# Filler matrix products on the tensor engine between routing, lane filling and the first expert step

A Trainium2 kernel in raw Bass, reviewed for correctness before it was run.

## The reference

~~~python
import numpy as np
import jax
import jax.numpy as jnp
def _softmax(x, axis=-1):
    return jax.nn.softmax(x, axis=axis)
def _gelu(x):
    return jax.nn.gelu(x, approximate=True)
def _silu(x):
    return jax.nn.silu(x)
def _sigmoid(x):
    return jax.nn.sigmoid(x)
def _layernorm(x, axis=-1, eps=1e-05):
    m = jnp.mean(x, axis=axis, keepdims=True)
    v = jnp.var(x, axis=axis, keepdims=True)
    return (x - m) / jnp.sqrt(v + eps)
def _scatter_add(tgt, idx, src, axis=0):
    return tgt.at[idx].add(src)
def _segment_sum(src, seg, n):
    return jax.ops.segment_sum(src, seg, n)
kernel_name = 'mk_xattn_ffn_d1_seqx_r4_57d4df'
def setup_inputs(seed: int=0):
    np.random.seed(seed)
    _w = jnp.asarray
    def _rec_inputs():
        import jax
        import jax.numpy as jnp
        _rk = jax.random.key(seed)
        x = 7.22e-05 + 1 * jax.random.normal(jax.random.fold_in(_rk, 1), (16, 112, 256), jnp.float32)
        _lenS = 112 - jax.random.randint(jax.random.fold_in(_rk, 7), (16,), 0, max(1, 112 // 4) + 1, jnp.int32)
        _lenS2 = 375 - jax.random.randint(jax.random.fold_in(_rk, 8), (16,), 0, max(1, 375 // 4) + 1, jnp.int32)
        _ctx_1024P = jax.random.normal(jax.random.fold_in(_rk, 11), (16, 16, 256), jnp.float32)
        _ctx_1024c = jax.random.dirichlet(jax.random.fold_in(_rk, 511), 0.3 * jnp.ones((16,), jnp.float32), (16, 375))
        _ctx_1024t = jnp.einsum('bsk,bkd->bsd', _ctx_1024c, _ctx_1024P)
        _ctx_1024t = _ctx_1024t * jax.lax.rsqrt(jnp.mean(jnp.square(_ctx_1024t)) + 1e-12) * 0.953939
        ctx_1024 = 4.13588e-05 + 0.999923 * (_ctx_1024t + 0.3 * jax.random.normal(jax.random.fold_in(_rk, 611), (16, 375, 256), jnp.float32))
        _validS = jnp.arange(112)[None, :] < _lenS[:, None]
        _validS2 = jnp.arange(375)[None, :] < _lenS2[:, None]
        _causal = jnp.tril(jnp.ones((112, 112), dtype=bool))
        mask_BxS2_ik0 = jnp.where(jnp.broadcast_to(_validS2[:, :], (16, 375)), 0, 1).astype(jnp.int32)
        return (x, ctx_1024, mask_BxS2_ik0)
    x, ctx_1024, mask_BxS2_ik0 = _rec_inputs()
    def _L0_xattn_setup():
        import jax, jax.numpy as jnp
        import numpy as np
        import math
        H = 16
        D_MODEL = 256
        D_K = D_MODEL // H
        B, S = (4, 512)
        NEG = -1000000000.0
        def _split_heads(x):
            b, s, _ = x.shape
            return x.reshape(b, s, H, D_K).transpose(0, 2, 1, 3)
        key = jax.random.key(seed)
        ks = jax.random.split(key, 13)
        scale = 1.0 / math.sqrt(D_MODEL)
        inp = {'query': jax.random.normal(ks[0], (B, S, D_MODEL), jnp.float32), 'key': jax.random.normal(ks[1], (B, S, D_MODEL), jnp.float32), 'value': jax.random.normal(ks[2], (B, S, D_MODEL), jnp.float32), 'mask': jax.random.randint(ks[3], (B, S), 0, 2, jnp.int32), 'Wq': jax.random.normal(ks[4], (D_MODEL, D_MODEL), jnp.float32) * scale, 'bq': jax.random.normal(ks[5], (D_MODEL,), jnp.float32) * scale, 'Wk': jax.random.normal(ks[6], (D_MODEL, D_MODEL), jnp.float32) * scale, 'bk': jax.random.normal(ks[7], (D_MODEL,), jnp.float32) * scale, 'Wv': jax.random.normal(ks[8], (D_MODEL, D_MODEL), jnp.float32) * scale, 'bv': jax.random.normal(ks[9], (D_MODEL,), jnp.float32) * scale, 'Wo': jax.random.normal(ks[10], (D_MODEL, D_MODEL), jnp.float32) * scale, 'bo': jax.random.normal(ks[11], (D_MODEL,), jnp.float32) * scale}
        return inp
    _L0_xattn_all = _L0_xattn_setup()
    _L0_xattn_in = {k: v for k, v in _L0_xattn_all.items() if k in ('Wq', 'bq', 'Wk', 'bk', 'Wv', 'bv', 'Wo', 'bo')}
    del _L0_xattn_all
    def _L0_ffn_setup():
        import jax, jax.numpy as jnp
        import numpy as np
        EPS = 1e-09
        key = jax.random.key(seed)
        k0, k1, k2, k3 = jax.random.split(key, 4)
        B, S, H, F, E = (4, 512, 256, 512, 8)
        return {'hidden_states': jax.random.normal(k0, (B, S, H), dtype=jnp.float32), 'router_w': jax.random.normal(k1, (H, E), dtype=jnp.float32) * 0.02, 'w1': jax.random.normal(k2, (E, H, F), dtype=jnp.float32) * 0.02, 'w2': jax.random.normal(k3, (E, F, H), dtype=jnp.float32) * 0.02}
    _L0_ffn_all = _L0_ffn_setup()
    _L0_ffn_in = {k: v for k, v in _L0_ffn_all.items() if k in ('router_w', 'w1', 'w2')}
    del _L0_ffn_all
    return {'x': x, 'ctx_1024': ctx_1024, 'mask_BxS2_ik0': mask_BxS2_ik0, 'L0_xattn_Wq': _L0_xattn_in['Wq'], 'L0_xattn_bq': _L0_xattn_in['bq'], 'L0_xattn_Wk': _L0_xattn_in['Wk'], 'L0_xattn_bk': _L0_xattn_in['bk'], 'L0_xattn_Wv': _L0_xattn_in['Wv'], 'L0_xattn_bv': _L0_xattn_in['bv'], 'L0_xattn_Wo': _L0_xattn_in['Wo'], 'L0_xattn_bo': _L0_xattn_in['bo'], 'L0_ffn_router_w': _L0_ffn_in['router_w'], 'L0_ffn_w1': _L0_ffn_in['w1'], 'L0_ffn_w2': _L0_ffn_in['w2']}
def reference(x, ctx_1024, mask_BxS2_ik0, L0_xattn_Wq, L0_xattn_bq, L0_xattn_Wk, L0_xattn_bk, L0_xattn_Wv, L0_xattn_bv, L0_xattn_Wo, L0_xattn_bo, L0_ffn_router_w, L0_ffn_w1, L0_ffn_w2):
    import jax
    import jax.numpy as jnp
    def _L0_xattn_ref(query, key, value, mask, Wq, bq, Wk, bk, Wv, bv, Wo, bo):
        import jax, jax.numpy as jnp
        import numpy as np
        import math
        H = 16
        D_MODEL = 256
        D_K = D_MODEL // H
        B, S = (4, 512)
        NEG = -1000000000.0
        def _split_heads(x):
            b, s, _ = x.shape
            return x.reshape(b, s, H, D_K).transpose(0, 2, 1, 3)
        q = _split_heads(query @ Wq.T + bq)
        k = _split_heads(key @ Wk.T + bk)
        v = _split_heads(value @ Wv.T + bv)
        scores = jnp.einsum('bhqd,bhkd->bhqk', q, k) / math.sqrt(D_K)
        m = mask[:, None, None, :]
        scores = jnp.where(m == 0, NEG, scores)
        p = jax.nn.softmax(scores, axis=-1)
        out = jnp.einsum('bhqk,bhkd->bhqd', p, v)
        out = out.transpose(0, 2, 1, 3).reshape(query.shape[0], -1, D_MODEL)
        return out @ Wo.T + bo
    def _L0_ffn_ref(hidden_states, router_w, w1, w2):
        import jax, jax.numpy as jnp
        import numpy as np
        EPS = 1e-09
        TOP_K = 2
        orig_shape = hidden_states.shape
        H = orig_shape[-1]
        E = router_w.shape[-1]
        flat = hidden_states.reshape(-1, H)
        T = flat.shape[0]
        gate_logits = flat @ router_w
        gate_probs = jax.nn.softmax(gate_logits, axis=-1)
        topk_w, topk_idx = jax.lax.top_k(gate_probs, TOP_K)
        topk_w = topk_w / jnp.clip(topk_w.sum(-1, keepdims=True), EPS)
        cw = jnp.zeros((T, E), dtype=flat.dtype).at[jnp.arange(T)[:, None], topk_idx].add(topk_w)
        h = jax.nn.silu(jnp.einsum('td,edf->etf', flat, w1))
        y = jnp.einsum('etf,efd->etd', h, w2)
        out = jnp.einsum('etd,te->td', y, cw)
        return out.reshape(orig_shape)
    x = x + _L0_xattn_ref(_layernorm(x, axis=-1), ctx_1024, ctx_1024, mask_BxS2_ik0, L0_xattn_Wq, L0_xattn_bq, L0_xattn_Wk, L0_xattn_bk, L0_xattn_Wv, L0_xattn_bv, L0_xattn_Wo, L0_xattn_bo)
    x = x + _L0_ffn_ref(_layernorm(x, axis=-1), L0_ffn_router_w, L0_ffn_w1, L0_ffn_w2)
    return x
_drawn_inputs = setup_inputs
def setup_inputs(seed=0):
    import zlib
    import numpy as np
    out = dict(_drawn_inputs(seed))
    spreads = {}
    factors = {'L0_xattn_bq': 3.8, 'L0_xattn_bk': 8.0}
    for name, (base, spread) in spreads.items():
        noise = np.random.default_rng([zlib.crc32(name.encode()), seed]).standard_normal(out[name].shape)
        drawn = base * np.exp(spread * noise) if base else spread * noise
        out[name] = jnp.asarray(drawn.astype(out[name].dtype))
    for name, factor in factors.items():
        out[name] = (out[name] * factor).astype(out[name].dtype)
    return out
~~~

## The kernel before

This version passed the check below.

Parts that the change does not touch are left out, as marked.

~~~python
from contextlib import ExitStack
import concourse.bass as bass
from concourse import mybir
F32 = mybir.dt.float32
F32R = mybir.dt.float32r
I32 = mybir.dt.int32
U8 = mybir.dt.uint8
ALU = mybir.AluOpType
ACT = mybir.ActivationFunctionType
AX = mybir.AxisListType
P = 128
B, S, D = 16, 112, 256
C = 375
CP = C + 1
H, DK = 16, 16
E, F = 8, 512
KD = D // P
KF = F // P
KT = 3
CT = C // KT
PAIRS = H // 2
QUADS = H // 4
T = B * S
NT = T // P
GB = 4
NG = B // GB
SG = GB * S
TG = 2 * P
NTG = T // TG
TOP = 2
STEPS = T * TOP // TG + E - 1
NB = 2 * STEPS
NEG = -1.0e9
NEG_HI = -1000079360.0
NEG_LO = NEG - NEG_HI
LN_EPS = 1e-5
SMALLEST = 1.1754944e-38
GATE_EPS = 1e-9
PARTS = 3
HALF = H // 2
R_MASK, R_MAX, ROWS = 96, 98, 100
RINGS = 3
VC = 32
MAGIC = 0x5f3759df
BK_ST, BK_MAX, BK_KV, BK_OUT = 0, 3, 5, 7
BK_AT = BK_MAX + 1
BK_T, BK_Y = 6, 4
BK_LAST_Y = 2
UNITS = ((0, 2), (2, 2), (4, 2), (6, 2), (8, 2), (10, 2), (12, 1), (13, 1))
XN_RINGS = 6
POOL_ADDS = (0, 3)
BK_PROJ = (5, 6, 5, 6, 5, 6, 4, 0)
BK_FLAT = (3, 5, 3, 5, 1, 2, 3, 5)
BK_RANK, BK_LATE, BK_PLACED, BK_TOKEN = 4, 6, 7, 0
EARLY_NT = 8
POOL_LANES = (11, 3)
REACH = T // P
ER = E * REACH
N_FILLS = 8
def ctx_home(n):
    return n if n < 2 else (0, 2, 1)[(n - 2) % 3]
def tiles_of(u):
    return slice(UNITS[u][0], UNITS[u][0] + UNITS[u][1])
def last_batch(u):
    return (P * tiles_of(u).stop - 1) // S
def lanes_of(part):
    tiles = (range(EARLY_NT), range(EARLY_NT, NT))[part]
    return [(c, n) for c in range(TOP) for n in tiles]
def dve_adds(g):
    return (2 * g,) if g in POOL_ADDS else (2 * g, 2 * g + 1)
def adds_to(g):
    return sum(len(dve_adds(k)) for k in range(g + 1))
class Batch:
    def __init__(self, i, off):
        self.i, self.off = i, off
        self.par, self.turn, self.n = off % 2, i + off // 2, 2 * i + off
        self.ring, self.lap = off % RINGS, off // RINGS
    def after(self, k):
        return Batch(self.i, self.off + k)
def xattn_moe_kernel(nc, x_rows, x_tiles, ctx_t, mask, wq_t, wk_t, wv_t, wo_t, bq, bk, bv, bo,
                     router_w, w1, w2, out):
    ctx = ExitStack()
    with ctx:
        def sem(name):
            return ctx.enter_context(nc.semaphore(name))
        base = (nc.sbuf_base + 63) // 64 * 64
        cursor = {"at": base, "top": base}
        def sb(name, shape, dt=F32):
            size = 1 if dt == U8 else 4
            for n in shape[1:]:
                size *= n
            off = cursor["at"]
            cursor["at"] += (size + 63) // 64 * 64
            cursor["top"] = max(cursor["top"], cursor["at"])
            return nc.alloc_sbuf_tensor_at(name, shape, dt, offset=off)
        ident = sb("ident", [P, P])
        hidden_at = cursor["at"]
        th = sb("attn_t_hi", [P, KD, T], F32R)
        tl = sb("attn_t_lo", [P, KD, T], F32R)
        hidden_end = cursor["at"]
        expert_odd_at = cursor["at"]
        wh = sb("attn_w_hi", [P, 4, KD, D], F32R)
        wl = sb("attn_w_lo", [P, 4, KD, D], F32R)
        expert_odd_end = cursor["at"]
        rw_raw = sb("router_raw", [P, KD, E])
        rw = sb("router_parts", [P, KD, 2 * E], F32R)
        reach = sb("reach", [1, E], F32R)
        bo_b = sb("bo_b", [P, D])
        bq_c = sb("bq_c", [P, KD])
        bk_c = sb("bk_c", [P, KD])
        bv_c = sb("bv_c", [P, KD])
        stats = sb("stats", [P, B, 6])
        moments = sb("moments", [P, B, 2])
        std = sb("std", [P, B])
        rstd = sb("rstd", [P, B])
        pos = sb("gate_pos", [P, NT, E])
        eps_c = sb("eps_c", [P, 1])
        n_numbers = P + TOP * NT + E + NB + E + NB
        numbers_i = sb("numbers_i", [P, n_numbers], I32)
        numbers = sb("numbers", [P, n_numbers])
        number_at = [0]
        def number_cols(n):
            number_at[0] += n
            return slice(number_at[0] - n, number_at[0])
        place_at, slot_at, reach_at, block_at, past_at, spare_at = (number_cols(n) for n in (P, TOP * NT, E, NB, E, NB))
        place_no = numbers[:, place_at]
        slot_no = numbers[:, slot_at].rearrange("p (c n) -> p c n", c=TOP)
        expert_reach, block_less_lane, lane_past = numbers[:, reach_at], numbers[:, block_at], numbers[:, past_at]
        spare_no = numbers[:, spare_at]
        rows_at = cursor["at"]
        w_raw0 = sb("w1_raw0", [P, KD, F]), sb("w2_raw0", [P, KF, D])
        wraw = [w_raw0[0][:, 0:2, 0:256], w_raw0[0][:, 0:2, 256:512],
                w_raw0[1][:, 0:2, :], w_raw0[1][:, 2:4, :]]
        shared = cursor["at"]
        xh = [sb(f"x_t_hi{p}", [P, KD, SG], F32R) for p in range(2)]
        xl = [sb(f"x_t_lo{p}", [P, KD, SG], F32R) for p in range(2)]
        q_end = cursor["at"]
        def expert_buffers(p):
            return (sb(f"w1_hi{p}", [P, KD, F], F32R), sb(f"w1_lo{p}", [P, KD, F], F32R),
                    sb(f"w2_hi{p}", [P, KF, D], F32R), sb(f"w2_lo{p}", [P, KF, D], F32R))
        cursor["at"] = shared
        x2 = sb("x2", [P, NT, D])
        assert cursor["at"] <= q_end, "x2 lies where the transposed rows were"
        cursor["at"] = q_end
        attn_start = cursor["at"]
        expert_even = expert_buffers(0)
        late_start, cursor["at"] = cursor["at"], attn_start
        placed = sb("placed", [P, TOP, NT, ER], F32R)
        assert cursor["at"] <= attn_start + 6 * KD * CP * 4, "lanes lie where the context's parts were"
        cursor["at"] = attn_start
        c_raw = [sb(f"ctx_raw{p}", [P, KD, CP]) for p in range(2)]
        ch = [sb(f"ctx_hi{p}", [P, KD, CP], F32R) for p in range(2)]
        cl = [sb(f"ctx_lo{p}", [P, KD, CP], F32R) for p in range(2)]
        kf = sb("k_f32", [P, KD, CP])
        kh = sb("k_hi", [P, KD, CP], F32R)
        kl = sb("k_lo", [P, KD, CP], F32R)
        ks = [sb(f"k_stack{p}", [P, HALF, CP], F32R) for p in range(RINGS - 1)]
        qs = [sb(f"q_stack{p}", [P, HALF, 2 * S], F32R) for p in range(RINGS - 1)]
        vx = [sb(f"v_wide{p}", [CT, KT, H, VC]) for p in range(2)]
        pf_at = cursor["at"]
        pf = [sb(f"probs{p}", [CT, KT, 4 * S]) for p in range(2)]
        pf_end, cursor["at"] = cursor["at"], pf_at
        m_all = sb("mask_all", [B, CP], I32)
        keep_all = sb("keep_all", [B, CP], U8)
        m_rows = sb("mask_rows", [B, 4, CP], F32R)
        masked = sb("masked", [B, CP])
        assert cursor["at"] <= pf_end, "the masks lie where the probabilities come"
        cursor["at"] = pf_end
        ot = sb("out_t", [P, QUADS * S])
        neg_max = sb("neg_max", [S, H])
        mx = sb("max_rows", [H, 2, S], F32R)
        rsum = sb("rsum", [S, H])
        ah = sb("attn_rows", [S, D])
        xr_at = cursor["at"]
        xr = sb("x_rows_sb", [S, B, D])
        qh = [sb(f"q_hi{p}", [P, KD, SG], F32R) for p in range(2)]
        ql = [sb(f"q_lo{p}", [P, KD, SG], F32R) for p in range(2)]
        q_f32_at = cursor["at"]
        qf = sb("q_f32", [P, KD, SG])
        queries_end, cursor["at"] = cursor["at"], xr_at
        first_queries = 4 * (B * D + 2 * KD * SG)
        ks.append(sb(f"k_stack{RINGS - 1}", [P, HALF, CP], F32R))
        qs.append(sb(f"q_stack{RINGS - 1}", [P, HALF, 2 * S], F32R))
        last_ring_end = cursor["at"]
        assert cursor["at"] <= xr_at + 4 * (B * D + KD * SG), "the last ring lies where x and the first q_hi were"
        cursor["at"] = third_ctx_at = xr_at + first_queries
        ch.append(sb("ctx_hi2", [P, KD, CP], F32R))
        cl.append(sb("ctx_lo2", [P, KD, CP], F32R))
        third_ctx_end = cursor["at"]
        assert cursor["at"] <= queries_end, "the third context lies where the queries' low parts were"
        cursor["at"] = queries_end
        keep = sb("keep", [P, B, CP], U8)
        cursor["at"] = late_start
        w1_all = sb("w1_all", [P, E, KD * F])
        w2_all = sb("w2_all", [P, E, KF * D])
        weights_end, cursor["at"] = cursor["at"], rows_at
        rows = [sb(f"rows{p}", [P, 2, D]) for p in range(RINGS)]
        step_no = sb("step_no", [1, STEPS, E])
        passed = sb("passed", [1, STEPS, E])
        lane_blocks = sb("lane_blocks", [P, E])
        assert cursor["at"] <= shared, "the gathered rows lie where the first raw weights were"
        cursor["at"] = rows_at
        xn2 = [sb(f"xn2_{p}", [P, 2, D]) for p in range(RINGS)]
        cursor["at"] = hidden_at
        ahead = sb("ahead", [P, max(EARLY_NT, NT - EARLY_NT), E, E])
        order = sb("order", [P, NT, E])
        cursor["at"] = hidden_at
        hf = [sb(f"h_f32{p}", [P, KF, TG]) for p in range(2)]
        hh = [sb(f"h_hi{p}", [P, KF, TG], F32R) for p in range(2)]
        hl = [sb(f"h_lo{p}", [P, KF, TG], F32R) for p in range(2)]
        assert cursor["at"] <= hidden_end, "the hidden rows lie where the transposed attention was"
        cursor["at"] = late_start
        y_back = sb("y_back", [P, NT, TOP, D])
        assert cursor["at"] <= weights_end, "the outputs come back where the experts' raw weights were"
        cursor["at"] = weights_end
        yo = [sb(f"y_out{p}", [P, 2, D]) for p in range(2)]
        assert cursor["at"] <= xr_at, "the outputs lie where the probabilities were"
        cursor["at"] = xr_at
        xn2 += [sb(f"xn2_{p}", [P, 2, D]) for p in range(RINGS, XN_RINGS)]
        cursor["at"] = xr_at
        is_place = sb("is_place", [P, TOP, NT, P], F32R)
        assert cursor["at"] <= last_ring_end, "places lie where the last ring was"
        cursor["at"] = last_ring_end
        ones = sb("ones", [P, P], F32R)
        earlier = sb("earlier", [P, P], F32R)
        block_of_lane = sb("block_of_lane", [P, NB], F32R)
        lane_tokens = sb("lane_tokens", [P, P], F32R)
        slot_i = sb("slot_of_row", [P, NB], I32)
        token_i = sb("token_of_row", [P, NB], I32)
        st2 = sb("stats2", [P, NT, 6])
        mo2 = sb("moments2", [P, NT, 2])
        block_start = sb("block_start", [P, E, T // TG])
        least = sb("least", [P, E, E])
        rows_below = sb("rows_below", [P, E, E])
        is_block = sb("is_block", [P, E, T // TG])
        blocks = sb("blocks", [P, E])
        blocks_to = sb("blocks_to", [P, E, E])
        block_end = sb("block_end", [P, E])
        first_row = sb("first_row", [P, E])
        step_expert = sb("step_expert", [1, STEPS])
        expert_of = sb("expert_of_step", [1, STEPS], I32)
        assert cursor["at"] <= third_ctx_at, "these lie where the first queries were"
        cursor["at"] = third_ctx_end
        zero_row = sb("zero_row", [1, D])
        assert cursor["at"] <= q_f32_at, "the zeros lie where the queries' last low part was"
        cursor["at"] = q_f32_at
        fh = [sb(f"flat_t_hi{p}", [P, KD, TG], F32R) for p in range(2)]
        fl = [sb(f"flat_t_lo{p}", [P, KD, TG], F32R) for p in range(2)]
        gates = [sb(f"gate{n}", [P, NT, E]) for n in range(7)]
        chosen = sb("chosen_experts", [P, TOP, NT, E])
        of_chosen = sb("of_chosen", [P, TOP, NT, E])
# ... lines 252 to 271 left out
        ps = ctx.enter_context(nc.psum_tensor("ps", [P, 8, 512], F32))
        mask_scratch = nc.dram_tensor("mask_scratch", [B, 4, CP], F32).ap()
        keep_scratch = nc.dram_tensor("keep_scratch", [B, CP], U8).ap()
        q_scratch = nc.dram_tensor("q_scratch", [KD, DK, PARTS, HALF, T], F32).ap()
        xn_rows = nc.dram_tensor("xn_rows", [T + 1, D], F32).ap()
        y_rows = nc.dram_tensor("y_rows", [TOP * (T + 1) + NB * P, D], F32).ap()
# ... lines 278 to 674 left out
        def _(act):
            def attn_weight(n):
                act.wait_ge(aw_in[n], 16)
                act.copy(wh[:, n, :, :], wraw[n]).then_inc(wh_ready, 1)
            def ctx_high(b):
                act.wait_ge(ctx_in[b.par], 32 * (b.turn + 1))
# ... lines 681 to 753 left out
            x_high(1)
            values(first, True)
            values(first, False)
            x_std(2)
# ... lines 758 to 769 left out
            def turn(b):
# ... lines 771 to 777 left out
                if has(after):
                    values(after, True)
                if has(b):
                    exps(b, 0)
# ... lines 782 to 883 left out
        def _(dve):
            def attn_weight_low(n):
                dve.wait_ge(wh_ready, n + 1)
                dve.tensor_tensor(wl[:, n, :, :], wraw[n], wh[:, n, :, :].bitcast(F32), ALU.subtract)\
                    .then_inc(wl_ready, 1)
            def keys(b, t):
# ... lines 890 to 903 left out
            def maxima(b, turns):
                for s in turns:
# ... lines 906 to 908 left out
                    dve.tensor_reduce(neg_max[:, s:s + 1], ps[0:S, BK_MAX + s % 2, 0:CP], AX.X, ALU.max,
                                      negate=True).then_inc(max_read, 1)
            def max_rows(b):
                dve.wait_ge(maxt_done, b.n + 1)
# ... lines 913 to 1266 left out
        def _(pe):
            def product(o, terms, first=True, final=True):
                for n, (lhs, rhs) in enumerate(terms):
                    last = pe.matmul(o, lhs, rhs, start=first and n == 0, stop=final and n == len(terms) - 1)
                return last
            def project_keys(b, t, halves=range(KD)):
# ... lines 1273 to 1285 left out
                m = slice(t * P, (t + 1) * P)
                terms = [(w[:, 0, k, m], c[home][:, k, :]) for k in halves for w, c in ((wh, ch), (wl, ch), (wh, cl))]
                last = product(ps[:, BK_KV + t, 0:CP], terms, first=0 in halves, final=KD - 1 in halves)
                if KD - 1 in halves:
                    last.then_inc(kproj_done, 1)
            def project_values(b, k3):
# ... lines 1292 to 1304 left out
                last = product(ps[0:CT, BK_KV + k3 // 2, D * (k3 % 2):D * (k3 % 2) + D],
                               [(c[ctx_home(b.n)][:, k, m], w[:, 2, k, :]) for k in range(KD)
                                for w, c in ((wh, ch), (wh, cl), (wl, ch))])
                if k3 != 0:
                    last.then_inc(vproj_done, 1)
            V_ORDER = (0, 2, 1)
            def head_scores(b, turns):
                for s in turns:
# ... lines 1313 to 1322 left out
                    pe.matmul(ps[0:S, BK_MAX + a, 0:CP], qs[b.ring][0:R_MAX, q, S * a:S * (a + 1)],
                              ks[b.ring][0:R_MAX, q, :], start=True, stop=True).then_inc(smax_done, 1)
            def max_transpose(b):
                pe.wait_ge(max_read, H * (b.n + 1))
                pe.transpose(ps[0:H, BK_MAX, 0:S], neg_max[:, :], ident[0:S, 0:S]).then_inc(maxt_done, 1)
            def quad_scores(b, j):
# ... lines 1329 to 1332 left out
                for k3 in range(KT):
                    for q in range(2):
                        last = pe.matmul(ps[0:CT, BK_ST + k3, 2 * S * q:2 * S * (q + 1)],
                                         ks[b.ring][0:ROWS, 2 * j + q, k3 * CT:(k3 + 1) * CT],
                                         qs[b.ring][0:ROWS, 2 * j + q, :], start=True, stop=True)
                last.then_inc(st_done, 1)
            def quad_outputs(b, j):
# ... lines 1340 to 1370 left out
            def project_output(u):
                if u == 0:
                    pe.wait_ge(wl_ready, 4)
                pe.wait_ge(th_ready, KD * (last_batch(u) + 1))
                pe.wait_ge(tl_ready, KD * (last_batch(u) + 1))
                if u in (0, 2):
                    pe.wait_ge(vx_ready, 2 * (B - 1 + u // 2))
                elif u in (1, 3):
                    pe.wait_ge(an_ready, B - 3 + u // 2)
                elif u == 4:
                    pe.wait_ge(resid_added, 3)
                elif u == 5:
                    pe.wait_ge(an_ready, B - 1)
                elif u == 7:
                    pe.wait_ge(pf_ready, QUADS * B)
                for a, n in enumerate(range(tiles_of(u).start, tiles_of(u).stop)):
                    m = slice(n * P, (n + 1) * P)
                    last = product(ps[:, BK_PROJ[u], D * a:D * (a + 1)],
                                   [(x[:, k, m], w[:, 3, k, :]) for k in range(KD)
                                    for x, w in ((th, wh), (th, wl), (tl, wh))])
                last.then_inc(oproj_done, 1)
            def flat_transpose(u):
                if u < 6:
                    pe.wait_ge(early_xn_ready, u + 1)
                else:
                    pe.wait_ge(late_xn_ready, u - 5)
                if u == 0:
                    pe.wait_ge(mx_ready, 2 * B)
                elif u == 1:
                    pe.wait_ge(resid_added, 5)
                elif u < 4:
                    pe.wait_ge(logits_read, u - 1)
                elif u < 6:
                    pe.wait_ge(pf_ready, QUADS * B)
                else:
                    pe.wait_ge(logits_read, u - 3)
                n = UNITS[u][1]
                for k in range(KD):
                    for a in range(n):
                        at = P * (n * k + a)
                        last = pe.transpose(ps[:, BK_FLAT[u], at:at + P], xn2[u % XN_RINGS][:, a, k * P:(k + 1) * P],
                                            ident[:, :])
                last.then_inc(ft_done, 1)
            def route(u):
                pe.wait_ge(fl_ready, u + 1)
                for a in range(UNITS[u][1]):
                    m = slice(a * P, (a + 1) * P)
                    for k in range(KD):
                        pe.matmul(ps[:, BK_FLAT[u], 2 * E * a:2 * E * (a + 1)], fh[u % 2][:, k, m], rw[:, k, :],
                                  start=k == 0, stop=False)
                        last = pe.matmul(ps[:, BK_FLAT[u], 2 * E * a:2 * E * a + E], fl[u % 2][:, k, m],
                                         rw[:, k, 0:E], start=False, stop=k == KD - 1)
                last.then_inc(logits_done, 1)
            def turn(b):
                after, before = b.after(1), b.after(-1)
                def heads(*numbers):
                    if has(after):
                        head_scores(after, numbers)
                def scores(j):
                    if has(b):
                        quad_scores(b, j)
                def outputs(of, j):
                    if has(of):
                        quad_outputs(of, j)
                def values(k3):
                    if has(after):
                        project_values(after, k3)
                def keys(t, *halves):
                    if has(b.after(3)):
                        project_keys(b.after(3), t, halves)
                    elif halves[-1] == KD - 1:
                        project_output(2 * (b.n - B + 3) + t)
                outputs(before, 2)
                heads(0)
                values(0)
                heads(1, 2)
                outputs(before, 3)
                heads(3)
                values(2)
                heads(4, 5)
                scores(0)
                heads(6)
                if has(before):
                    out_transpose(before)
                heads(7)
                values(1)
                heads(8, 9)
                scores(1)
                heads(10)
                outputs(b, 0)
                heads(11)
                keys(0, 0)
                heads(12)
                scores(2)
                heads(13)
                keys(0, 1)
                heads(14)
                keys(1, 0)
                heads(15)
                keys(1, 1)
                scores(3)
                if has(after):
                    max_transpose(after)
                if has(before):
                    attn_transpose(before)
                outputs(b, 1)
            first = Batch(0, 0)
            def x_transpose(g):
                pe.wait_ge(xn_ready, GB * (g + 1))
                if g == 0:
                    pe.wait_ge(ident_set, 2)
                else:
                    pe.wait_ge(xl_ready, g)
                for k in range(KD):
                    for b in range(GB):
                        last = pe.transpose(ps[:, k, S * b:S * (b + 1)], xr[:, GB * g + b, k * P:(k + 1) * P],
                                            ident[0:S, 0:S])
                last.then_inc(xt_done, 1)
            def project_queries(g):
                pe.wait_ge(wl_ready, 2)
                pe.wait_ge(xl_ready, g + 1)
                for t in range(KD):
                    if g >= 1:
                        pe.wait_ge(qf_ready, 2 * g - 1 + t)
                    m = slice(t * P, (t + 1) * P)
                    product(ps[:, (2, BK_OUT)[t], 0:SG],
                            [(w[:, 1, k, m], x[g % 2][:, k, :]) for k in range(KD)
                             for w, x in ((wh, xh), (wl, xh), (wh, xl))]).then_inc(qproj_done, 1)
            pe.wait_ge(wl_ready, 1)
            for t in range(KD):
                project_keys(first, t)
            x_transpose(0)
            project_queries(0)
            x_transpose(1)
            pe.wait_ge(wl_ready, 3)
            for k3 in V_ORDER:
                project_values(first, k3)
            for t in range(KD):
                project_keys(first.after(1), t)
            project_queries(1)
            x_transpose(2)
            pe.wait_ge(filled, 6)
            head_scores(first, range(0, 8))
            project_queries(2)
            x_transpose(3)
            project_queries(3)
            head_scores(first, range(8, H))
            max_transpose(first)
            for t in range(KD):
                project_keys(first.after(2), t)
            pe.wait_ge(qf_ready, KD * NG)
            for b in range(B - 1):
                turn(Batch(0, b))
            def rank_early():
                pe.wait_ge(tri_set, 2)
                pe.wait_ge(both_ready, 1)
                wide = EARLY_NT * E
                pe.matmul(ps[:, BK_RANK, 0:wide], earlier[:, :], both[:, 0:EARLY_NT, :].rearrange("p n e -> p (n e)"),
                          start=True, stop=False)
                pe.wait_ge(sel_set, 1)
                pe.matmul(ps[:, BK_RANK, 0:wide].rearrange("p (n e) -> p n e", e=E), ones[0:1, :],
                          reach.rearrange("p (a e) -> p a e", a=1).to_broadcast([1, EARLY_NT, E]), start=False, stop=False)
                for n in range(EARLY_NT - 1):
                    last = pe.matmul(ps[:, BK_RANK, (n + 1) * E:wide].rearrange("p (n e) -> p n e", e=E), ones[:, :],
                                     both[:, n:n + 1, :].to_broadcast([P, EARLY_NT - 1 - n, E]), start=False,
                                     stop=n == EARLY_NT - 2)
                last.then_inc(ranked, 1)
            def rank_late():
                pe.wait_ge(both_ready, 3)
                late = NT - EARLY_NT
                cols = ps[:, BK_LATE, 0:(late + 1) * E].rearrange("p (n e) -> p n e", e=E)
                pe.matmul(cols, ones[:, :], both_early[:, :].rearrange("p (a e) -> p a e", a=1)
                          .to_broadcast([P, late + 1, E]), start=True, stop=False)
                pe.matmul(cols[:, 0:late, :], ones[0:1, :],
                          reach.rearrange("p (a e) -> p a e", a=1).to_broadcast([1, late, E]), start=False, stop=False)
                pe.matmul(cols[:, 0:late, :], earlier[:, :], both[:, EARLY_NT:NT, :], start=False, stop=False)
                for n in range(late):
                    last = pe.matmul(cols[:, n + 1:late + 1, :], ones[:, :],
                                     both[:, EARLY_NT + n:EARLY_NT + n + 1, :].to_broadcast([P, late - n, E]),
                                     start=False, stop=n == late - 1)
                last.then_inc(ranked, 1)
            def fill_lanes(part):
                def fill(c, n, first, final):
                    return pe.matmul(ps[0:ER, BK_PLACED, 0:P], placed[:, c, n, :], is_place[:, c, n, :],
                                     start=first, stop=final)
                both_choices = lanes_of(part)
                on_pool, on_dve = both_choices[:POOL_LANES[part]], both_choices[POOL_LANES[part]:]
                dve_before = 0 if part == 0 else TOP * EARLY_NT - POOL_LANES[0]
                pe.wait_ge(places_ready, TOP * (part + 1))
                pe.wait_ge(dve_lanes, dve_before + len(on_dve))
                for a, (c, n) in enumerate(on_dve):
                    last = fill(c, n, part == 0 and a == 0, False)
                for a, (c, n) in enumerate(on_pool):
                    pe.wait_ge(pool_lanes, (0 if part == 0 else POOL_LANES[0]) + a + 1)
                    last = fill(c, n, False, part == 1 and a == len(on_pool) - 1)
                if part == 1:
                    last.then_inc(lanes_filled, 1)
            def list_rows():
                pe.wait_ge(lanes_read, 1)
                pe.wait_ge(lane_blocks_ready, 1)
                pe.matmul(ps[:, BK_TOKEN, 0:NB], lane_tokens[0:ER, :], block_of_lane[0:ER, :], start=True, stop=True)\
                    .then_inc(tokens_listed, 1)
            def rows_transpose(t):
                pe.wait_ge(rows_in[t.ring], 32 * (t.lap + 1))
                if not early(t, 2):
                    pe.wait_ge(rl_ready, t.n - 1)
                for k in range(KD):
                    for a in range(2):
                        last = pe.transpose(ps[:, BK_T + t.par, TG * k + P * a:TG * k + P * (a + 1)],
                                            rows[t.ring][:, a, k * P:(k + 1) * P], ident[:, :])
                last.then_inc(rt_done, 1)
            def hidden(t):
                pe.wait_ge(rh_ready, t.n + 1)
                pe.wait_ge(w1l_ready, t.n + 1)
                if not early(t, 2):
                    pe.wait_ge(hf_ready, t.n - 1)
                for f in range(KF):
                    c = slice(f * P, (f + 1) * P)
                    o = ps[:, 2 * t.par + f // 2, TG * (f % 2):TG * (f % 2 + 1)]
                    product(o, [(w[t.par][:, k, c], fh[t.par][:, k, :]) for k in range(KD) for w in (w1h, w1l)], final=False)
                    if f == 0:
                        pe.wait_ge(rl_ready, t.n + 1)
                    last = product(o, [(w1h[t.par][:, k, c], fl[t.par][:, k, :]) for k in range(KD)], first=False)
                last.then_inc(h_done, 1)
            def expert_out(t):
                pe.wait_ge(hh_ready, t.n + 1)
                pe.wait_ge(w2l_ready, t.n + 1)
                if not early(t, 2):
                    pe.wait_ge(y_copied, t.n - 1)
                for a in range(2):
                    m = slice(a * P, (a + 1) * P)
                    o = ps[:, y_bank(t, a), D * a:D * (a + 1)]
                    product(o, [(hh[t.par][:, f, m], w[t.par][:, f, :]) for f in range(KF) for w in (w2h, w2l)],
                            final=False)
                    if a == 0:
                        pe.wait_ge(hl_ready, t.n + 1)
                    last = product(o, [(hl[t.par][:, f, m], w2h[t.par][:, f, :]) for f in range(KF)], first=False)
                    if a == 0 and t.n == STEPS - 1:
                        last.then_inc(y_first_done, 1)
                last.then_inc(y_done, 1)
            def step(t):
                if is_step(t):
                    hidden(t)
                if is_step(t.after(1)):
                    rows_transpose(t.after(1))
                if is_step(t.after(-1)):
                    expert_out(t.after(-1))
            last = Batch(0, B - 1)
            before = last.after(-1)
            quad_outputs(before, 2)
            flat_transpose(0)
            project_output(4)
            quad_scores(last, 0)
            quad_outputs(before, 3)
            flat_transpose(1)
            route(0)
            quad_scores(last, 1)
            out_transpose(before)
            quad_outputs(last, 0)
            flat_transpose(2)
            attn_transpose(before)
            quad_scores(last, 2)
            project_output(5)
            quad_outputs(last, 1)
            quad_scores(last, 3)
            project_output(6)
            quad_outputs(last, 2)
            route(1)
            quad_outputs(last, 3)
            flat_transpose(3)
            flat_transpose(4)
            out_transpose(last)
            route(2)
            attn_transpose(last)
            route(3)
            flat_transpose(5)
            route(4)
            project_output(7)
            flat_transpose(6)
            rank_early()
            route(5)
            flat_transpose(7)
            route(6)
            route(7)
            rank_late()
            fill_lanes(0)
            fill_lanes(1)
            list_rows()
            for n in range(-1, STEPS + 1):
                step(Batch(0, n))
def kernel(x, ctx_1024, mask_BxS2_ik0, L0_xattn_Wq, L0_xattn_bq, L0_xattn_Wk, L0_xattn_bk, L0_xattn_Wv,
           L0_xattn_bv, L0_xattn_Wo, L0_xattn_bo, L0_ffn_router_w, L0_ffn_w1, L0_ffn_w2):
    import numpy as np
    import concourse.bacc as bacc
    from concourse.bass_utils import run_bass_kernel_spmd
    def halves(w):
        return np.ascontiguousarray(np.asarray(w)).reshape(KD, P, -1)
    def by_dim(w):
        w = np.asarray(w)
        return np.ascontiguousarray(w.reshape(w.shape[0], KD, HALF, DK).swapaxes(2, 3)).reshape(w.shape)
    def columns(v):
        return np.ascontiguousarray(v.reshape(KD, P).T)
    x = np.asarray(x)
    arrays = {
        "x_rows": x,
        "x_tiles": x.reshape(NT, P, D),
        "ctx_t": np.ascontiguousarray(np.asarray(ctx_1024).transpose(2, 0, 1)).reshape(KD, P, B, C),
        "mask": np.asarray(mask_BxS2_ik0),
        "wq_t": halves(by_dim(np.asarray(L0_xattn_Wq).T)),
        "wk_t": halves(by_dim(np.asarray(L0_xattn_Wk).T)),
        "wv_t": halves(np.asarray(L0_xattn_Wv).T),
        "wo_t": halves(np.asarray(L0_xattn_Wo).T),
        "bq": columns(by_dim(np.asarray(L0_xattn_bq).reshape(1, D))),
        "bk": columns(by_dim(np.asarray(L0_xattn_bk).reshape(1, D))),
        "bv": columns(np.asarray(L0_xattn_bv)),
        "bo": np.asarray(L0_xattn_bo).reshape(1, D),
        "router_w": halves(L0_ffn_router_w),
        "w1": np.ascontiguousarray(np.asarray(L0_ffn_w1)).reshape(E, KD, P, F),
        "w2": np.ascontiguousarray(np.asarray(L0_ffn_w2)).reshape(E, KF, P, D),
    }
    nc = bacc.Bacc("TRN2", target_bir_lowering=False, num_devices=1)
    args = [nc.dram_tensor(n, a.shape, mybir.dt.from_np(a.dtype), kind="ExternalInput").ap()
            for n, a in arrays.items()]
    args.append(nc.dram_tensor("out", (NT, P, D), F32, kind="ExternalOutput").ap())
    xattn_moe_kernel(nc, *args)
    r = run_bass_kernel_spmd(nc, [arrays], core_ids=[0])
    return np.asarray(r.results[0]["out"]).reshape(B, S, D)
~~~

## The change

Between the last routing product and the first expert step, the tensor engine mostly waits for ranks, lanes, token lists and gathered rows. The change fills those gaps with products whose results nobody uses, so that the array stays active and enters the expert steps at its full clock. `keep_busy(products)` multiplies two slices of the resident output-projection weights into the first 256 columns of PSUM bank `BK_SPARE`. It is called with 10, 10, 4 and 22 products around `rank_late`, `fill_lanes` and `list_rows`.

~~~diff
--- before.py
+++ after.py
@@ -52,8 +52,9 @@
 BK_PROJ = (5, 6, 5, 6, 5, 6, 4, 0)
 BK_FLAT = (3, 5, 3, 5, 1, 2, 3, 5)
 BK_RANK, BK_LATE, BK_PLACED, BK_TOKEN = 4, 6, 7, 0
 EARLY_NT = 8
+BK_SPARE = 2
 POOL_LANES = (11, 3)
 REACH = T // P
 ER = E * REACH
 N_FILLS = 8
@@ -1564,8 +1565,11 @@
                     pe.wait_ge(pool_lanes, (0 if part == 0 else POOL_LANES[0]) + a + 1)
                     last = fill(c, n, False, part == 1 and a == len(on_pool) - 1)
                 if part == 1:
                     last.then_inc(lanes_filled, 1)
+            def keep_busy(products):
+                for _ in range(products):
+                    pe.matmul(ps[:, BK_SPARE, 0:D], wh[:, 3, 0, 0:P], wh[:, 3, 1, :], start=True, stop=True)
             def list_rows():
                 pe.wait_ge(lanes_read, 1)
                 pe.wait_ge(lane_blocks_ready, 1)
                 pe.matmul(ps[:, BK_TOKEN, 0:NB], lane_tokens[0:ER, :], block_of_lane[0:ER, :], start=True, stop=True)\
@@ -1651,12 +1655,16 @@
             route(5)
             flat_transpose(7)
             route(6)
             route(7)
+            keep_busy(10)
             rank_late()
+            keep_busy(10)
             fill_lanes(0)
+            keep_busy(4)
             fill_lanes(1)
             list_rows()
+            keep_busy(22)
             for n in range(-1, STEPS + 1):
                 step(Batch(0, n))
 def kernel(x, ctx_1024, mask_BxS2_ik0, L0_xattn_Wq, L0_xattn_bq, L0_xattn_Wk, L0_xattn_bk, L0_xattn_Wv,
            L0_xattn_bv, L0_xattn_Wo, L0_xattn_bo, L0_ffn_router_w, L0_ffn_w1, L0_ffn_w2):
~~~

## The check

The check is the build for the chip, then a run in the instruction-level simulator with its race detector on. The run must end, and the outputs must be finite and agree with the reference within bounds. The ways it can end:

A. it passes
B. a data race: two accesses to the same memory (SBUF, PSUM or DRAM) that nothing orders, a PSUM bank conflict among them
C. a semaphore race: a wait that different increments can meet, or an increment or clear that is not ordered with a wait and can change what the wait sees
D. deadlock or hang: instructions wait on each other for ever, whether the build finds the cycle, the simulator stops, or the run times out
E. NaN or inf turns up in an output or on the way
F. wrong values: finite, but they differ from the reference by more than the check allows
G. a read of memory that was never written or still holds another tile's data, or an access out of bounds
H. the build refuses the kernel: no space, an operand or instruction that the hardware rules do not allow, or a check of the builder such as low-precision accumulation
I. the chip stops the program with an error

## The review, before the run

`keep_busy` has no `wait_ge` and no `then_inc`. Its accesses are therefore ordered only by waits the tensor engine has already taken, and by later increments that other engines wait on. It writes `ps[:, 2, 0:256]` and reads `wh[:, 3, 0, 0:P]` and `wh[:, 3, 1, :]`.

**PSUM bank 2, earlier readers.**
- The score tiles used banks 0 to 2 (`BK_ST + k3`). `flat_transpose(4)` and `(5)` wait `pf_ready, QUADS * B`, so the exponentials have finished with bank 2. Safe.
- `BK_FLAT[5]` is 2, so unit 5's transpose and its logits also live there. `route(5)` waits `fl_ready` 6, which covers the split of the transposed rows. Safe.
- `route(5)` then leaves logits in columns 0:32 of bank 2, since `UNITS[5]` has two tiles. Another engine reads them and raises `logits_read`. Overwriting them needs `logits_read >= 6`.
- Before the first `keep_busy(10)`, the largest such wait is in `flat_transpose(7)`: `pe.wait_ge(logits_read, u - 3)`, which is 4. That covers units 0 to 3 only.
- `route(7)` waits `fl_ready` 8. This helps only if the engine raising `fl_ready` reads unit 5's logits before splitting unit 7, and the code shown does not establish that.
- `rank_late` begins with `pe.wait_ge(both_ready, 3)`, which should follow every logits read. The first ten products are issued before it.

So the first call can write bank 2 while unit 5's logits are being read. The Trainium skill's PSUM page says the chip does not arbitrate a matmul write against a read of the same bank and quadrant. The later three calls come after `both_ready` 3 and are safe on this point.

**PSUM bank 2, later users.** `hidden` for odd steps writes banks 2 and 3. It is on the same engine and starts with `start=True`, so leftovers do not matter. Nobody reads the filler results. `BK_RANK`, `BK_LATE`, `BK_PLACED` and `BK_TOKEN` are banks 4, 6, 7 and 0, so the open group in bank 7 across `fill_lanes(0)`, `keep_busy(4)` and `fill_lanes(1)` is not disturbed.

**SBUF: `wh`.** `expert_odd_at` and `expert_odd_end` bracket `wh` and `wl`, 8 KiB each per partition. `expert_buffers` makes four 4 KiB tensors in the order w1 high, w1 low, w2 high, w2 low. The odd set fits the 16 KiB exactly.
- `wh[:, 3]` is bytes 6144 to 8191. That is the second half of the odd w1 low part, `w1_lo1[:, 1, :]`.
- Before the change, the last read of `wh` was `project_output(7)`, which raises `oproj_done`. That count is the natural guard for step 1's weights.
- Now 46 products read the region after that increment, and no new increment covers them.
- Step 0's weights lie over `placed`, so they should wait for `lanes_filled`. If step 1's split follows in program order, the first 24 products are covered.
- The final 22 are issued after `list_rows`. The next increment after them is `rt_done` from `rows_transpose` of step 0. If step 1's low split is prepared while rows are gathered, nothing orders its write against these reads. It would be safe only if the split comes after work that waits for `rt_done`.

**Other checks.**
- Operands: stationary [128,128] and moving [128,256], both F32R as in `project_output`. The output is 1 KiB, inside one bank. Legal.
- `wh[:, 3]` is written (`wl_ready` 4 was waited for in `project_output(0)`), and there is no uninitialised read.
- Semaphores: none is touched and no count moves, so there is no new deadlock or semaphore race.
- Numerics: the results are discarded. Values could go wrong only if logits are clobbered, and the race detector should report that first.

The least trustworthy place is `keep_busy` itself: a borrowed bank and a borrowed weight buffer, both reused by others, with no semaphore for either. The omitted engine programs could close one of the two holes by accident of order, but both would have to be closed.

Chances: A 22%, B 70%, C 1%, D 1%, E 1%, F 2%, G 1%, H 1%, I 1%.

Forecast: B

## The result

The version failed with a data race.

~~~text
PsumBankConflict: PSUM bank conflict (core 0): PE WRITE(ps) and the earlier DVE READ(ps) both use PSUM bank 2, partitions 0-31, and nothing orders them: the earlier instruction is DVE instruction #534 and engine PE is only synchronized with DVE instructions through #532. Two engines may not access one 2048-byte PSUM bank within the same 32-partition quadrant at the same time, reads included and whether or not their bytes overlap (here partitions 0-127 on DVE and 0-127 on PE): the bank is one single-ported RAM per partition and the hardware does not arbitrate. On trn2 the NEFF runs to completion and NRT reports TRAINIUM_NC_ERROR_TYPE_PSUM_COLLISION (NRT_EXEC_COMPLETED_WITH_ERR, code 1004), a colliding read can return corrupted data and a colliding Activation or DVE write is mostly dropped; measured for every pairing of a PE write, an Activation read or write and a DVE read or write in one block, clean across quadrants and across banks. Order the two with a semaphore wait, or put them on different banks. (neuron-cc's scheduler fences such pairs, in a pass concourse does not run; Tile serializes the accesses to each PSUM bank.)
Prior Instruction I-3527 : DVE TensorReduce wait:S[logits_done]>=6 out=[dt.float32@gate0_167_set+80:[[112, 128], [1, 16]]] in=[dt.float32@ps_set+1024:[[4096, 128], [16, 2], [1, 8], [8, 2]]] op=AluOpType.add axis=AxisListType.X  update:S[logits_read]++1
Current Instruction I-7168 :  PE Matmult out=[dt.float32@ps_set+1024:[[4096, 128], [1, 256]]] in=[dt.float32r@attn_w_hi_52_set+1792:[[2048, 128], [1, 256]], dt.float32r@attn_w_hi_52_set+1536:[[2048, 128], [1, 128]]] start_tensor_calc=True stop_tensor_calc=True tile_size=(128, 128) tile_position=(0, 0) 
~~~

## The repair

A later version passed the same check. Against the failing version:

~~~diff
--- before.py
+++ after.py
@@ -47,19 +47,18 @@
 BK_T, BK_Y = 6, 4
 BK_LAST_Y = 2
 UNITS = ((0, 2), (2, 2), (4, 2), (6, 2), (8, 2), (10, 2), (12, 1), (13, 1))
 XN_RINGS = 6
 POOL_ADDS = (0, 3)
 BK_PROJ = (5, 6, 5, 6, 5, 6, 4, 0)
 BK_FLAT = (3, 5, 3, 5, 1, 2, 3, 5)
 BK_RANK, BK_LATE, BK_PLACED, BK_TOKEN = 4, 6, 7, 0
 EARLY_NT = 8
-BK_SPARE = 2
 POOL_LANES = (11, 3)
 REACH = T // P
 ER = E * REACH
 N_FILLS = 8
 def ctx_home(n):
     return n if n < 2 else (0, 2, 1)[(n - 2) % 3]
 def tiles_of(u):
     return slice(UNITS[u][0], UNITS[u][0] + UNITS[u][1])
 def last_batch(u):
@@ -1560,21 +1559,21 @@
                 pe.wait_ge(places_ready, TOP * (part + 1))
                 pe.wait_ge(dve_lanes, dve_before + len(on_dve))
                 for a, (c, n) in enumerate(on_dve):
                     last = fill(c, n, part == 0 and a == 0, False)
                 for a, (c, n) in enumerate(on_pool):
                     pe.wait_ge(pool_lanes, (0 if part == 0 else POOL_LANES[0]) + a + 1)
                     last = fill(c, n, False, part == 1 and a == len(on_pool) - 1)
                 if part == 1:
                     last.then_inc(lanes_filled, 1)
-            def keep_busy(products):
+            def keep_busy(products, bank):
                 for _ in range(products):
-                    pe.matmul(ps[:, BK_SPARE, 0:D], wh[:, 3, 0, 0:P], wh[:, 3, 1, :], start=True, stop=True)
+                    pe.matmul(ps[:, bank, 0:D], wh[:, 3, 0, 0:P], wh[:, 3, 1, :], start=True, stop=True)
             def list_rows():
                 pe.wait_ge(lanes_read, 1)
                 pe.wait_ge(lane_blocks_ready, 1)
                 pe.matmul(ps[:, BK_TOKEN, 0:NB], lane_tokens[0:ER, :], block_of_lane[0:ER, :], start=True, stop=True)\
                     .then_inc(tokens_listed, 1)
             def rows_transpose(t):
                 pe.wait_ge(rows_in[t.ring], 32 * (t.lap + 1))
                 if not early(t, 2):
                     pe.wait_ge(rl_ready, t.n - 1)
@@ -1650,26 +1649,26 @@
             flat_transpose(5)
             route(4)
             project_output(7)
             flat_transpose(6)
             rank_early()
             route(5)
             flat_transpose(7)
             route(6)
             route(7)
-            keep_busy(10)
+            keep_busy(10, BK_PROJ[7])
             rank_late()
-            keep_busy(10)
+            keep_busy(10, BK_PROJ[7])
             fill_lanes(0)
-            keep_busy(4)
+            keep_busy(4, BK_PROJ[7])
             fill_lanes(1)
             list_rows()
-            keep_busy(22)
+            keep_busy(22, BK_FLAT[5])
             for n in range(-1, STEPS + 1):
                 step(Batch(0, n))
 def kernel(x, ctx_1024, mask_BxS2_ik0, L0_xattn_Wq, L0_xattn_bq, L0_xattn_Wk, L0_xattn_bk, L0_xattn_Wv,
            L0_xattn_bv, L0_xattn_Wo, L0_xattn_bo, L0_ffn_router_w, L0_ffn_w1, L0_ffn_w2):
     import numpy as np
     import concourse.bacc as bacc
     from concourse.bass_utils import run_bass_kernel_spmd
     def halves(w):
         return np.ascontiguousarray(np.asarray(w)).reshape(KD, P, -1)
~~~

## Which parts matter

Each of these was run through the same check:

- the repair without its part at lines 56 to 56 (from `BK_SPARE = 2`) of the failing version: passed the check

## Why

The fault is that `keep_busy(10)`, placed between `route(7)` and `rank_late()`, writes PSUM bank 2 without waiting for that bank's last reader. The helper contains no wait, and its target is `ps[:, BK_SPARE, 0:D]` with `BK_SPARE = 2`.

Bank 2 is not spare at that point. `BK_FLAT = (3, 5, 3, 5, 1, 2, 3, 5)` gives it to unit 5. `route(5)` leaves two tiles of 16 logit columns there and raises `logits_done` for the sixth time.

Both instructions in the message can be identified:
- The prior one is a DVE TensorReduce with `wait:S[logits_done]>=6`. It reads `ps_set+1024`, which is 2 × 512 fp32 and so the start of bank 2, over 2 × 8 × 2 = 32 elements. It updates `logits_read`. This is the read of unit 5's logits.
- The current one is a matmul into `ps_set+1024`, 256 columns wide. Its operands start at `attn_w_hi` elements 1536 and 1792, which are `wh[:, 3, 0, 0:P]` and `wh[:, 3, 1, :]`. This is `keep_busy`.

After `route(5)` the tensor engine runs `flat_transpose(7)`, `route(6)`, `route(7)` and then the fillers. The largest wait on `logits_read` by then is `pe.wait_ge(logits_read, u - 3)` with u = 7, which is 4. Unit 5's read is the sixth. None of the other waits reaches far enough either, since the message says PE is synchronized through DVE instruction #532 and the read is #534. Nothing makes the filler wait for this read, so the filler write can meet it or come before it.

The message does not number the call, but the first call fits best. `rank_late` waits `both_ready, 3` and uses `both[:, EARLY_NT:NT, :]`, tiles 8 to 13. Unit 5 covers tiles 10 and 11, so that wait must follow the read of its logits. The later calls come after it.

The repair gives `keep_busy` a `bank` argument. The first three calls go to `BK_PROJ[7]`, bank 0. Its last user before them is `project_output(7)`, and `flat_transpose(7)` waits `late_xn_ready` 2 for the rows normalised from that output. The reader of bank 0 has therefore finished before the first filler. This removes the race at its cause; it does not merely hide it from the check.

The last call stays on bank 2, now written `BK_FLAT[5]`. Bank 0 would not do there, because `list_rows` has just written `ps[:, BK_TOKEN, 0:NB]` into bank 0 for another engine to read. By then `both_ready` 3 has been waited for, so bank 2 is free.

Deleting `BK_SPARE = 2` has nothing to do with the cure: the repair without that part passed. The change for the last call only names the same bank differently.

Moving only the first call to bank 0, issuing it after `rank_late`, or putting `pe.wait_ge(logits_read, 6)` before it should also remove the conflict. None of these was run.

The evidence does not settle which wait brings PE to DVE #532, nor where the DVE program places #532, because those lines are left out.

## On a chip

Yes, if the two meet in time: the skill's PSUM page says a tensor-engine write beside a VectorE read of one bank and quadrant is not arbitrated, raises `PSUM_COLLISION` with status 1004, and mostly gives the reader wrong data. Even without meeting in one cycle, a filler that runs first overwrites the 32 logit columns, by the code, and the routing would then use values that are not logits. No run shown says whether the timing on a chip would bring either about.

## The review in hindsight

The review forecast B and named the place that failed. The step that decided it was the count: "Overwriting them needs `logits_read >= 6`", set against the 4 that `flat_transpose(7)` waits for. It did not let `fl_ready` 8 close the gap without a line to show it, and the tool's #532 against #534 confirms that this wait, like the rest, fell short. It also separated the first call from the later three through `both_ready, 3`. The passing repair agrees for the last call, which still writes bank 2.

The second suspicion did not turn out to be a fault. The repair keeps all 46 filler products reading `wh[:, 3]` and passed, so something in the lines left out orders those reads before the odd expert weights are written, or keeps those weights off these bytes. The review put that as a condition ("It would be safe only if"), so the pass does not contradict it.

## What to carry to other kernels

When instructions are added only to keep an engine busy, their scratch target still needs an owner check: find each other engine's last access to that PSUM bank and the wait on the writing engine that covers it, with the counts written out. A bank that looks idle in the writer's own program can still be waiting to be read by another engine, and discarded results do not excuse the write. Do this for each call site, since the bank that is free at one point may hold live data at the next; here the repair used bank 0 for three calls and bank 2 for the fourth.
